# A change to a kernel

A Trainium2 kernel in raw Bass. Each change is traced through the code before it is run; then its result is given, and at the end why.

## The inputs

From the reference program:

~~~python
kernel_name = 'mk_xattn_seq_d1_seqx_r2_13e2b8'
_drawn_inputs = setup_inputs
def setup_inputs(seed: int=0):
    np.random.seed(seed)
    _w = jnp.asarray
    def _rec_inputs():
        import jax
        import jax.numpy as jnp
        _rk = jax.random.key(seed)
        x = -0.0002928 + 1 * jax.random.normal(jax.random.fold_in(_rk, 1), (8, 1024, 512), jnp.float32)
        _lenS = 1024 - jax.random.randint(jax.random.fold_in(_rk, 7), (8,), 0, max(1, 1024 // 4) + 1, jnp.int32)
        _lenS2 = 64 - jax.random.randint(jax.random.fold_in(_rk, 8), (8,), 0, max(1, 64 // 4) + 1, jnp.int32)
        _ctx_1024P = jax.random.normal(jax.random.fold_in(_rk, 11), (8, 16, 512), jnp.float32)
        _ctx_1024c = jax.random.dirichlet(jax.random.fold_in(_rk, 511), 0.3 * jnp.ones((16,), jnp.float32), (8, 64))
        _ctx_1024t = jnp.einsum('bsk,bkd->bsd', _ctx_1024c, _ctx_1024P)
        _ctx_1024t = _ctx_1024t * jax.lax.rsqrt(jnp.mean(jnp.square(_ctx_1024t)) + 1e-12) * 0.953939
        ctx_1024 = -1.39393e-06 + 0.999914 * (_ctx_1024t + 0.3 * jax.random.normal(jax.random.fold_in(_rk, 611), (8, 64, 512), jnp.float32))
        return (x, ctx_1024)
    x, ctx_1024 = _rec_inputs()
    def _L0_xattn_setup():
        import jax, jax.numpy as jnp
        import numpy as np
        D_MODEL = 512
        NUM_HEADS = 16
        D_K = D_MODEL // NUM_HEADS
        LN_EPS = 1e-05
        key = jax.random.key(seed)
        ks = jax.random.split(key, 9)
        B, S = (2, 1024)
        scale = 1.0 / np.sqrt(D_MODEL)
        return {'query': jax.random.normal(ks[0], (B, S, D_MODEL), jnp.float32), 'key': jax.random.normal(ks[1], (B, S, D_MODEL), jnp.float32), 'value': jax.random.normal(ks[2], (B, S, D_MODEL), jnp.float32), 'w_q': jax.random.normal(ks[3], (D_MODEL, D_MODEL), jnp.float32) * scale, 'w_k': jax.random.normal(ks[4], (D_MODEL, D_MODEL), jnp.float32) * scale, 'w_v': jax.random.normal(ks[5], (D_MODEL, D_MODEL), jnp.float32) * scale, 'w_o': jax.random.normal(ks[6], (D_MODEL, D_MODEL), jnp.float32) * scale, 'b_o': jnp.zeros((D_MODEL,), jnp.float32), 'ln_gamma': jnp.ones((D_MODEL,), jnp.float32), 'ln_beta': jnp.zeros((D_MODEL,), jnp.float32)}
    _L0_xattn_all = _L0_xattn_setup()
    _L0_xattn_in = {k: v for k, v in _L0_xattn_all.items() if k in ('w_q', 'w_k', 'w_v', 'w_o', 'b_o', 'ln_gamma', 'ln_beta')}
    del _L0_xattn_all
    return {'x': x, 'ctx_1024': ctx_1024, 'L0_xattn_w_q': _L0_xattn_in['w_q'], 'L0_xattn_w_k': _L0_xattn_in['w_k'], 'L0_xattn_w_v': _L0_xattn_in['w_v'], 'L0_xattn_w_o': _L0_xattn_in['w_o'], 'L0_xattn_b_o': _L0_xattn_in['b_o'], 'L0_xattn_ln_gamma': _L0_xattn_in['ln_gamma'], 'L0_xattn_ln_beta': _L0_xattn_in['ln_beta']}
def setup_inputs(seed=0):
    import zlib
    import numpy as np
    out = dict(_drawn_inputs(seed))
    spreads = {'L0_xattn_b_o': (0.0, 0.1),
     'L0_xattn_ln_gamma': (1.0, 0.2),
     'L0_xattn_ln_beta': (0.0, 0.1)}
    factors = {}
    for name, (base, spread) in spreads.items():
        noise = np.random.default_rng([zlib.crc32(name.encode()), seed]).standard_normal(out[name].shape)
        drawn = base * np.exp(spread * noise) if base else spread * noise
        out[name] = jnp.asarray(drawn.astype(out[name].dtype))
    for name, factor in factors.items():
        out[name] = (out[name] * factor).astype(out[name].dtype)
    return out
~~~

## The kernel

This version passes the check below. Parts that the changes do not touch are left out, as marked.

~~~python
from contextlib import ExitStack
import concourse.bass as bass
from concourse import mybir
def cross_attention_kernel(nc, xT, x, ctxT, wqT, wkT, wvT, woT, b_o, gamma, beta, out):
    fp32, fp32r = mybir.dt.float32, mybir.dt.float32r
    ALU, ACT, AX = mybir.AluOpType, mybir.ActivationFunctionType, mybir.AxisListType
    P = 128
    DM, ROWS = xT.shape
    CTX_ROWS = ctxT.shape[1]
    BATCHES, HEADS = 8, 16
    KEYS = CTX_ROWS // BATCHES
    DK = DM // HEADS
    KT = DM // P
    CHUNK = 512
    CHUNKS = ROWS // CHUNK
    G = KT
    SLOTS = CHUNKS * G
    TILES = ROWS // P
    PER_BATCH = SLOTS // BATCHES
    OUT_LAG = 7
    SPLIT_AHEAD = 5
    BY_VECTOR = (57, 58, 61, 63)
    WARM = 10
    SCALE = float(DK) ** -0.5
    EPS = 1e-5
    assert CHUNKS == 2 * BATCHES and 2 * KEYS == P and KT * P == DM and TILES == SLOTS and DK == 32
    def wait(eng, sem, value):
        if value > 0:
            eng.wait_ge(sem, value)
# ... lines 30 to 32 left out
    with ExitStack() as ctx:
        def sb(name, shape, dt, stack=ctx):
            return stack.enter_context(nc.sbuf_tensor(name, shape, dt))
        def sem(name):
            return ctx.enter_context(nc.semaphore(name))
        def tiled(names, dt, stack=ctx):
            return [sb(name, [P, KT, DM], dt, stack) for name in names]
# ... lines 40 to 43 left out
            wv_lo, wv_hi = tiled(("wv_lo", "wv_hi"), fp32r, first)
        z, y = (sb(n, [P, 4, DM], fp32) for n in ("z", "y"))
        wq_hi, wo_hi = tiled(("wq_hi", "wo_hi"), fp32r)
        keys_hi, keys_lo = (sb(n, [P, BATCHES, G, KEYS], fp32r) for n in ("keys_hi", "keys_lo"))
        values = sb("values", [P, BATCHES, G, 2, DK], fp32)
        ones = sb("ones", [P, DK], fp32)
        kbd_hi, kbd_lo = sb("kbd_hi", [P, 2, G, P], fp32r), sb("kbd_lo", [P, 2, G, P], fp32r)
        gamma_row, beta_row, bias_row = (sb(n, [P, DM], fp32) for n in ("gamma_row", "beta_row", "bias_row"))
        signs = sb("signs", [P, 2, KEYS], fp32)
        select = sb("select", [P, P], fp32r)
        xT_raw = sb("xT_raw", [P, KT, CHUNK], fp32)
        x_hi, x_lo = sb("x_hi", [P, 2, KT, CHUNK], fp32r), sb("x_lo", [P, 2, KT, CHUNK], fp32r)
        q_hi, q_lo = sb("q_hi", [P, 2, CHUNK], fp32r), sb("q_lo", [P, 2, CHUNK], fp32r)
        turned = sb("turned", [P, 2 * CHUNK], fp32)
        max_rows = sb("max_rows", [P, 2, CHUNK], fp32r)
        probs = sb("probs", [P, 2, 2, CHUNK], fp32)
# ... lines 60 to 75 left out
        def ps(name, banks):
            return ctx.enter_context(nc.psum_tensor(name, [P, banks, 512], fp32))
        ps_s, ps_q, ps_o = ps("ps_s", 6), ps("ps_q", 1), ps("ps_o", 1)
        def scores(n):
            return ps_s[:, 2 * (n % 3):2 * (n % 3) + 2, :]
        def context_and_sums(n):
            return scores(n)
# ... lines 83 to 86 left out
        def by_scalar(i):
            return i - sum(d < i for d in BY_VECTOR)
# ... lines 89 to 94 left out
        y_stored = [sem(f"y_stored{s}") for s in range(4)]
        keys_zeroed, consts_done, ones_done = sem("keys_zeroed"), sem("consts_done"), sem("ones_done")
        select_filled = sem("select_filled")
        first_keys_hi_done, first_keys_lo_done = sem("first_keys_hi_done"), sem("first_keys_lo_done")
        keys_product, keys_hi_done, keys_lo_done = sem("keys_product"), sem("keys_hi_done"), sem("keys_lo_done")
        values_product, even_values_done, odd_values_done = (
            sem("values_product"), sem("even_values_done"), sem("odd_values_done"))
        kbd_filled = [sem(f"kbd_filled{s}") for s in range(2)]
        ctx_hi_done, wk_hi_done, wq_hi_done, wv_hi_done, wo_hi_done = (
            sem(f"{n}_hi_done") for n in ("ctx", "wk", "wq", "wv", "wo"))
        ctx_lo_done, wk_lo_done, wq_lo_done, wv_lo_done, wo_lo_done = (
            sem(f"{n}_lo_done") for n in ("ctx", "wk", "wq", "wv", "wo"))
        x_hi_done, x_lo_done = sem("x_hi_done"), sem("x_lo_done")
        q_product, q_hi_done, q_lo_done = sem("q_product"), sem("q_hi_done"), sem("q_lo_done")
        scores_done, turned_done, half_max_done = sem("scores_done"), sem("turned_done"), sem("half_max_done")
        upper_max_done, row_max_done, max_hi_done = sem("upper_max_done"), sem("row_max_done"), sem("max_hi_done")
        max_lo_done, max_turned_done = sem("max_lo_done"), sem("max_turned_done")
# ... lines 112 to 114 left out
        c_product, log_sum_done, inverse_done, c_raw_done = (
            sem(n) for n in ("c_product", "log_sum_done", "inverse_done", "c_raw_done"))
# ... lines 117 to 122 left out
        mean_negated_done = sem("mean_negated_done")
        def key_blocks(t, s, j):
            return t[DK * j:DK * (j + 1), s, :, KEYS * (j % 2):KEYS * (j % 2 + 1)]
        def fill_keys(queue, b, part, j):
            t, bd = ((keys_hi, kbd_hi), (keys_lo, kbd_lo))[part]
            queue.dma_start(key_blocks(bd, b % 2, j).bitcast(fp32), t[DK * j:DK * (j + 1), b, :, :].bitcast(fp32)
                            ).then_inc(kbd_filled[b % 2], 16)
        def projected_values(parity, head):
            return ps_o[KEYS * parity:KEYS * (parity + 1), 0, :].rearrange(
                "k (g p h d) -> k g p h d", g=G, p=2, h=2)[:, :, :, head, :]
        block = ctx.enter_context(nc.Block())
        @block.sync
        def _(sp):
            def load(raw, k, src, loaded):
                sp.dma_start(raw[:, k, :], src[k, :, :]).then_inc(loaded[k], 16)
# ... lines 138 to 159 left out
            def load_x(i):
                wait(sp, z_done, i - 7)
                sp.dma_start(x_raw[:, i % 8, :], x[P * i:P * (i + 1), :]).then_inc(x_loaded[i % 8], 16)
            def fill_max_rows(n):
                sp.wait_ge(max_turned_done, n + 1)
                wait(sp, shifted_done, n - 1)
                for row in (0, 64):
                    sp.dma_start(max_rows[row:row + 8, n % 2, :].bitcast(fp32).rearrange("p (b j) -> p b j", j=32),
                                 max_turned[:, n % 2, :]).then_inc(max_rows_filled[n % 2], 16)
            def load_ahead(t):
                u = t + SPLIT_AHEAD + 3
                if u < SLOTS:
                    sp.wait_ge(x_lo_done, u - KT + 1)
                    load_xT(u)
            def next_keys(t):
                b, r = t // PER_BATCH + 1, t % PER_BATCH
                if b < BATCHES and r < 4:
                    if r == 0:
                        wait(sp, scores_done, t)
                    for f in (2 * r, 2 * r + 1):
                        fill_keys(sp, b, f // 4, f % 4)
            def store(i):
                if i in BY_VECTOR:
                    sp.wait_ge(last_y_done, BY_VECTOR.index(i) + 1)
                else:
                    sp.wait_ge(y_done, by_scalar(i) + 1)
                sp.dma_start(out[P * i:P * (i + 1), :], y[:, i % 4, :]).then_inc(y_stored[i % 4], 16)
            for quadrant, head in enumerate((0, 2, 1, 3)):
                sp.dma_start(wo_raw[DK * quadrant:DK * (quadrant + 1), :, :],
                             woT.rearrange("(k h d) n -> h d k n", k=KT, h=4)[head, :, :, :]).then_inc(wo_loaded, 16)
            sp.dma_start(bias_row[:, :], b_o.partition_broadcast(P)).then_inc(bias_loaded, 16)
            for row, src in ((gamma_row, gamma), (beta_row, beta)):
                sp.dma_start(row[:, :], src.partition_broadcast(P)).then_inc(gains_loaded, 16)
            for i in range(4):
                load_x(i)
            sp.wait_ge(keys_zeroed, 4)
            sp.wait_ge(keys_lo_done, G)
            for t in range(OUT_LAG):
                fill_max_rows(t)
                load_ahead(t)
# ... lines 200 to 208 left out
                fill_max_rows(t - 1)
                next_keys(t)
            fill_max_rows(SLOTS - 1)
            for i in (55, 56, 57, 58, 59, 60, 61, 63, 62):
                store(i)
            for s in range(4):
                sp.wait_ge(y_stored[s], 16 * TILES // 4)
        @block.tensor
        def _(pe):
            def three_passes(dst, pairs, first=True, last=True):
                passes = [p for (l_hi, l_lo), (r_hi, r_lo) in pairs
                          for p in ((l_lo, r_hi), (l_hi, r_lo), (l_hi, r_hi))]
# ... lines 221 to 223 left out
                return mm
            pe.wait_ge(keys_zeroed, 1)
            for _ in range(WARM):
                nc.tensor.matmul(ps_s[:, 5, :], kbd_hi[:, 0, 0, :], kbd_hi[:, 0, :, :], start=True, stop=True)
            for k in range(KT):
                pe.wait_ge(ctx_lo_done, k + 1)
                pe.wait_ge(wk_lo_done, k + 1)
                for g in range(G):
# ... lines 232 to 234 left out
                                      first=(k == 0), last=(k == KT - 1))
                    if k == KT - 1:
                        mm.then_inc(keys_product, 1)
            def project_queries(n):
                c, g = divmod(n, G)
                wait(pe, q_lo_done, n)
                if g == 0 and c > 0:
                    pe.wait_ge(x_lo_done, KT * (c + 1))
                for k in range(KT):
                    if n == 0:
                        pe.wait_ge(x_lo_done, k + 1)
                        pe.wait_ge(wq_lo_done, k + 1)
                    mm = three_passes(ps_q[:, 0, :], [
                        ((wq_hi[:, k, g * P:(g + 1) * P], wq_lo[:, k, g * P:(g + 1) * P]),
                         (x_hi[:, c % 2, k, :], x_lo[:, c % 2, k, :]))], first=(k == 0), last=(k == KT - 1))
                mm.then_inc(q_product, 1)
            def project_values(b2, ks):
# ... lines 252 to 260 left out
                                      first=(k == 0), last=(k == KT - 1))
                if ks[-1] == KT - 1:
                    mm.then_inc(values_product, 1)
            def score(n, steps=range(3)):
                b, g, s = n // PER_BATCH, n % G, n % 2
                if steps[0] == 0:
                    wait(pe, q_lo_done, n + 1)
                    if n == 0:
                        pe.wait_ge(first_keys_hi_done, 4)
                        pe.wait_ge(first_keys_lo_done, 4)
                    elif n % PER_BATCH == 0:
                        pe.wait_ge(kbd_filled[b % 2], 16 * 8 * ((b + 1) // 2))
                    wait(pe, c_raw_done, n - 2)
                passes = ((kbd_lo, q_hi), (kbd_hi, q_lo), (kbd_hi, q_hi))
                for step in steps:
                    lhs, rhs = passes[step]
                    for pair in range(2):
                        rows = slice(64 * pair, 64 * (pair + 1))
                        mm = nc.tensor.matmul(scores(n)[:, pair, :], lhs[rows, b % 2, g, :], rhs[rows, s, :],
                                              start=(step == 0), stop=(step == 2))
                if steps[-1] == 2:
                    mm.then_inc(scores_done, 1)
            def subtract_max(n):
                if n == 0:
                    pe.wait_ge(select_filled, 16 * 8)
                pe.wait_ge(max_rows_filled[n % 2], 32 * (n // 2 + 1))
                for pair in range(2):
                    rows = slice(64 * pair, 64 * (pair + 1))
                    mm = nc.tensor.matmul(scores(n)[:, pair, :], select[rows, :], max_rows[rows, n % 2, :],
                                          start=False, stop=True, skip_group_check=True)
                mm.then_inc(shifted_done, 1)
            def combine_values(n):
                b, g = n // PER_BATCH, n % G
                pe.wait_ge(exp_done, n + 1)
                if n == 0:
                    pe.wait_ge(ones_done, 1)
                if n % PER_BATCH == 0:
                    pe.wait_ge(odd_values_done if b % 2 else even_values_done, 2 * (b // 2 + 1))
                for what in range(2):
                    for pair in range(2):
                        for head in range(2):
                            rows, col = slice(64 * head, 64 * (head + 1)), 64 * (what ^ head) + 32 * pair
                            mm = nc.tensor.matmul(context_and_sums(n)[col:col + DK, what, :],
                                                  ones[rows, :] if what else values[rows, b, g, pair, :],
                                                  probs[rows, n % 2, pair, :], start=True, stop=True)
                mm.then_inc(c_product, 1)
            def project_output(i, ks=range(KT)):
                c, t = divmod(i, G)
                rows = slice(t * P, (t + 1) * P)
                if ks[0] == 0:
                    if i == TILES - OUT_LAG:
                        pe.wait_ge(q_lo_done, SLOTS)
                    elif i >= TILES - 2:
                        pe.wait_ge(c_raw_done, 62)
                    elif i < TILES - OUT_LAG:
                        pe.wait_ge(z_done, i)
# ... lines 317 to 328 left out
            def project_both(n, i, second):
                qc, g = divmod(n, G)
                oc, t = divmod(i, G)
                lower, upper = slice(0, 64), slice(64, 128)
                dims, tile = slice(g * P, (g + 1) * P), slice(t * P, (t + 1) * P)
                w, x_ = (wq_hi, wq_lo), (x_hi, x_lo)
                cx, wo = (c_hi[oc % 2], c_lo[oc % 2]), (wo_hi, wo_lo)
                def query(half, k, step):
                    l, r = ((1, 0), (0, 1), (0, 0))[step]
                    return nc.tensor.matmul(ps_q[:, 0, :], w[l][half, k, dims], x_[r][half, qc % 2, k, :],
                                            start=(half is lower and k == 0 and step == 0),
                                            stop=(half is upper and k == KT - 1 and step == 2))
                def output(half, k, step):
                    l, r = ((1, 0), (0, 1), (0, 0))[step]
                    return nc.tensor.matmul(ps_o[:, 0, :], cx[l][half, k, tile], wo[r][half, k, :],
                                            start=(half is upper and k == 0 and step == 0),
                                            stop=(half is lower and k == KT - 1 and step == 2))
                if not second:
                    if i == 0:
                        pe.wait_ge(wo_lo_done, KT)
                        pe.wait_ge(even_values_done, 2 * KT)
                        pe.wait_ge(odd_values_done, 2 * KT)
                    wait(pe, z_done, i)
                    wait(pe, q_lo_done, n)
                    for k in range(KT):
                        if t == 0:
                            pe.wait_ge(c_lo_done, G * oc + k + 1)
                        if g == 0:
                            pe.wait_ge(x_lo_done, KT * qc + k + 1)
                        for step in range(3):
                            query(lower, k, step)
                            mm = output(upper, k, step)
                    mm.then_inc(first_halves_done, 1)
                else:
                    pe.wait_ge(first_halves_done, i + 1)
                    for k in range(KT):
                        for step in range(3):
                            mm_q, mm_o = query(upper, k, step), output(lower, k, step)
                            if k == KT - 1 and step == 2:
                                mm_q.then_inc(q_product, 1)
                                mm_o.then_inc(o_product, 1)
# ... lines 370 to 386 left out
            for t in range(OUT_LAG, SLOTS - 1):
                project_both(t + 1, t - OUT_LAG, False)
                subtract_max(t - 2)
                score(t, range(1))
                project_both(t + 1, t - OUT_LAG, True)
                score(t, range(1, 3))
                combine_values(t - 2)
            subtract_max(61)
            project_output(56, range(KT))
# ... lines 396 to 413 left out
        def _(act):
            nc.scalar.preload_act_table_set("natural_log_exp_and_others")
            def to_hi(dst, src):
                return nc.scalar.activation(dst, src, ACT.Copy)
            def split_hi(hi, raw, k, loaded, done):
                act.wait_ge(loaded[k], 16)
                to_hi(hi[:, k, :], raw[:, k, :]).then_inc(done, 1)
            def split_x(u):
                c, k = divmod(u, KT)
                act.wait_ge(xT_loaded[k], 16 * (c + 1))
                if k == 0:
                    wait(act, q_product, KT * (c - 1))
                to_hi(x_hi[:, c % 2, k, :], xT_raw[:, k, :]).then_inc(x_hi_done, 1)
            def even_values(b2):
                act.wait_ge(values_product, b2 + 1)
                for head in range(2):
                    to_hi(values[64 * head:64 * (head + 1), 2 * b2, :, :, :], projected_values(0, head)
                          ).then_inc(even_values_done, 1)
            def queries_to_hi(n):
                wait(act, scores_done, n - 1)
                act.wait_ge(q_product, n + 1)
                to_hi(q_hi[:, n % 2, :], ps_q[:, 0, :]).then_inc(q_hi_done, 1)
            def negate_max(n):
                act.wait_ge(row_max_done, n + 1)
                wait(act, max_turned_done, n)
                nc.scalar.activation(max_hl[:, 1, :], max_hl[:, 0, :].bitcast(fp32), ACT.Identity, scale=-1.0
                                     ).then_inc(max_hi_done, 1)
            def log_sums(n):
                act.wait_ge(c_product, n + 1)
                wait(act, c_raw_done, n)
                nc.scalar.activation(inverse[0:64, :], context_and_sums(n)[64:128, 1, :], ACT.Ln)
                nc.scalar.activation(inverse[64:128, :], context_and_sums(n)[0:64, 1, :], ACT.Ln).then_inc(log_sum_done, 1)
            def invert_sums(n):
                act.wait_ge(log_sum_done, n + 1)
                nc.scalar.activation(inverse[:, :], inverse[:, :], ACT.Exp, scale=-1.0).then_inc(inverse_done, 1)
            def context_to_hi(n):
                c, g = divmod(n, G)
                if n == 0:
                    act.wait_ge(keys_product, G)
                if n == G:
                    act.wait_ge(values_product, KT)
                if g == 0:
                    wait(act, o_product, G * (c - 1))
                act.wait_ge(c_raw_done, n + 1)
                to_hi(c_hi[c % 2][:, g, :], c_raw[:, :]).then_inc(c_hi_done, 1)
            def invert_deviation(i):
                s = i % 8
                act.wait_ge(mean_var_done, i + 1)
                wait(act, normed_done, i - 7)
                nc.scalar.activation(log_var[:, s:s + 1], mean_var[:, s, 1:2], ACT.Ln, bias=eps_column[:, :]
                                     ).then_inc(log_var_done, 1)
                act.wait_ge(log_var_done, i + 1)
                nc.scalar.activation(rstd[:, s:s + 1], log_var[:, s:s + 1], ACT.Exp, scale=-0.5
                                     ).then_inc(rstd_done, 1)
            def normalise(i):
                s, c = i % 4, i % 8
                act.wait_ge(shift_done, by_scalar(i) + 1)
                wait(act, y_stored[s], 16 * (i // 4))
                nc.scalar.activation(y[:, s, :], z[:, s, :], ACT.Identity, bias=shift[:, c:c + 1],
                                     scale=rstd[:, c:c + 1]).then_inc(normed_done, 1)
            def shift_mean(i):
                c = i % 8
                nc.scalar.activation(shift[:, c:c + 1], mean_var[:, c, 0:1], ACT.Identity, scale=-1.0
                                     ).then_inc(mean_negated_done, 1)
                act.wait_ge(mean_negated_done, by_scalar(i) - by_scalar(59) + 1)
                act.wait_ge(rstd_done, i + 1)
                nc.scalar.activation(shift[:, c:c + 1], shift[:, c:c + 1], ACT.Identity, scale=rstd[:, c:c + 1]
                                     ).then_inc(shift_done, 1)
            def exponentiate(n):
                act.wait_ge(shifted_done, n + 1)
                wait(act, c_product, n - 1)
                nc.scalar.activation(probs[:, n % 2, :, :], scores(n), ACT.Exp,
                                     scale=SCALE).then_inc(exp_done, 1)
# ... lines 487 to 490 left out
                split_hi(wq_hi, wq_raw, k, wq_loaded, wq_hi_done)
            for u in range(KT):
                split_x(u)
            for g in range(G):
                act.wait_ge(keys_product, g + 1)
                to_hi(keys_hi[:, :, g, :], ps_s[:, g, :].rearrange("p (b k) -> p b k", k=KEYS)).then_inc(keys_hi_done, 1)
            act.wait_ge(keys_zeroed, 4)
            act.wait_ge(keys_hi_done, G)
            for j in range(4):
                to_hi(key_blocks(kbd_hi, 0, j), keys_hi[DK * j:DK * (j + 1), 0, :, :].bitcast(fp32)
                      ).then_inc(first_keys_hi_done, 1)
            queries_to_hi(0)
            for u in range(KT, SPLIT_AHEAD):
                split_x(u)
            for t in range(OUT_LAG):
# ... lines 506 to 511 left out
                    exponentiate(t - 2)
                if t >= 3:
                    context_to_hi(t - 3)
                    queries_to_hi(t + 1)
                split_x(t + SPLIT_AHEAD)
                if 2 <= t < 2 + KT:
                    if t == 2:
                        act.wait_ge(wo_loaded, 16 * 4)
                    to_hi(wo_hi[:, t - 2, :], wo_raw[:, t - 2, :]).then_inc(wo_hi_done, 1)
                if t < 3:
                    queries_to_hi(t + 1)
                    negate_max(t)
                if t % 2 == 0:
                    even_values(t // 2)
            for t in range(OUT_LAG, SLOTS - 1):
                i = t - OUT_LAG - 1
                if i >= 1:
                    normalise(i - 1)
                log_sums(t - 3)
                invert_sums(t - 3)
                if t + SPLIT_AHEAD < SLOTS:
                    split_x(t + SPLIT_AHEAD)
                negate_max(t - 1)
                exponentiate(t - 2)
                context_to_hi(t - 3)
                if i >= 0:
                    invert_deviation(i)
                queries_to_hi(t + 1)
            normalise(54)
            log_sums(60)
            invert_sums(60)
            exponentiate(61)
            context_to_hi(60)
            invert_deviation(55)
            negate_max(62)
# ... lines 547 to 573 left out
        def _(dve):
            def to_lo(dst, whole, hi):
                return nc.vector.tensor_tensor(dst, whole, hi.bitcast(fp32), ALU.subtract)
            def split_lo(raw, hi, lo, k, hi_done, lo_done):
                dve.wait_ge(hi_done, k + 1)
                to_lo(lo[:, k, :], raw[:, k, :], hi[:, k, :]).then_inc(lo_done, 1)
            def odd_values(b2):
                dve.wait_ge(values_product, b2 + 1)
                for head in range(2):
                    nc.vector.tensor_copy(values[64 * head:64 * (head + 1), 2 * b2 + 1, :, :, :],
                                          projected_values(1, head)).then_inc(odd_values_done, 1)
            def queries_to_lo(n):
                dve.wait_ge(q_hi_done, n + 1)
                to_lo(q_lo[:, n % 2, :], ps_q[:, 0, :], q_hi[:, n % 2, :]).then_inc(q_lo_done, 1)
            for t in (kbd_hi, kbd_lo):
                for half in range(2):
                    nc.vector.memset(t[:, half, :, :].bitcast(fp32), 0.0).then_inc(keys_zeroed, 1)
            for k in range(KT):
                split_lo(ctx_raw, ctx_hi, ctx_lo, k, ctx_hi_done, ctx_lo_done)
                split_lo(wk_raw, wk_hi, wk_lo, k, wk_hi_done, wk_lo_done)
            for k in range(KT):
                split_lo(wq_raw, wq_hi, wq_lo, k, wq_hi_done, wq_lo_done)
            for k in range(KT):
                dve.wait_ge(x_hi_done, k + 1)
                to_lo(x_lo[:, 0, k, :], xT_raw[:, k, :], x_hi[:, 0, k, :]).then_inc(x_lo_done, 1)
            for g in range(G):
                dve.wait_ge(keys_hi_done, g + 1)
                to_lo(keys_lo[:, :, g, :], ps_s[:, g, :].rearrange("p (b k) -> p b k", k=KEYS), keys_hi[:, :, g, :]
                      ).then_inc(keys_lo_done, 1)
            for j in range(4):
                dims = slice(DK * j, DK * (j + 1))
                to_lo(key_blocks(kbd_lo, 0, j), ps_s[dims, 0:G, 0:KEYS], keys_hi[dims, 0, :, :]
                      ).then_inc(first_keys_lo_done, 1)
            queries_to_lo(0)
            def turn_scores(n):
                dve.wait_ge(scores_done, n + 1)
                nc.vector.transpose(turned[:, :], scores(n).rearrange("p b r -> p (b r)")
                                    ).then_inc(turned_done, 1)
            def half_maxima(n):
                dve.wait_ge(turned_done, n + 1)
                nc.vector.tensor_reduce(half_max[:, 0, :], turned[:, :].rearrange("p (b i) -> p b i", i=32),
                                        axis=AX.X, op=ALU.max).then_inc(half_max_done, 1)
            def fold_halves(n):
                dve.wait_ge(half_max_done, n + 1)
                if n == 0:
                    dve.wait_ge(consts_done, 1)
                for first in (0, 64):
                    nc.vector.tensor_reduce(half_max[first:first + 32, 1, :],
                                            half_max[first + 32:first + 64, 0, :].unsqueeze(2),
                                            axis=AX.X, op=ALU.max).then_inc(upper_max_done, 1)
                dve.wait_ge(upper_max_done, 2 * (n + 1))
                wait(dve, max_hi_done, n)
                nc.vector.tensor_reduce(max_hl[:, 0, :].bitcast(fp32), half_max[:, :, :].rearrange("p h b -> p b h"),
                                        axis=AX.X, op=ALU.max).then_inc(row_max_done, 1)
            def turn_max(n):
                dve.wait_ge(max_hi_done, n + 1)
                for first in (0, 64):
                    nc.vector.tensor_reduce(max_hl[first + 32:first + 64, 1, :].bitcast(fp32),
                                            max_hl[first:first + 32, :, :].bitcast(fp32).rearrange("p h b -> p b h"),
                                            axis=AX.X, op=ALU.add).then_inc(max_lo_done, 1)
                dve.wait_ge(max_lo_done, 2 * (n + 1))
                if n >= 2:
                    dve.wait_ge(max_rows_filled[n % 2], 32 * (n // 2))
                nc.vector.transpose(max_turned[:, n % 2, :], max_hl[:, 1, :].bitcast(fp32)).then_inc(max_turned_done, 1)
            def divide(n):
                dve.wait_ge(inverse_done, n + 1)
                wait(dve, c_lo_done, n)
                nc.vector.tensor_tensor(c_raw[:, :], context_and_sums(n)[:, 0, :], inverse[:, :], ALU.mult).then_inc(c_raw_done, 1)
            def add_residual(i):
                dve.wait_ge(o_product, i + 1)
                dve.wait_ge(x_biased, i + 1)
                if i - 4 in BY_VECTOR:
                    dve.wait_ge(last_scaled_done, BY_VECTOR.index(i - 4) + 1)
                elif i >= 4:
                    dve.wait_ge(normed_done, by_scalar(i - 4) + 1)
                nc.vector.tensor_tensor(z[:, i % 4, :], out_bank(i), x_raw[:, i % 8, :], ALU.add).then_inc(z_done, 1)
            def statistics(i):
                dve.wait_ge(z_done, i + 1)
                nc.vector.bn_stats(stats[:, i % 8, :], z[:, i % 4, :]).then_inc(stats_done, 1)
                dve.wait_ge(stats_done, i + 1)
                wait(dve, shift_done, i - 7)
                nc.vector.bn_aggr(mean_var[:, i % 8, :], stats[:, i % 8, :]).then_inc(mean_var_done, 1)
# ... lines 656 to 672 left out
            for t in range(OUT_LAG):
                if t >= 4:
                    turn_max(t - 1)
                if t >= 3:
                    divide(t - 3)
                    queries_to_lo(t + 1)
                turn_scores(t)
                if t == OUT_LAG - 1:
                    odd_values(t // 2)
                half_maxima(t)
                fold_halves(t)
                if t < 3:
                    queries_to_lo(t + 1)
                    turn_max(t)
                if t % 2 == 0 and t < OUT_LAG - 1:
                    odd_values(t // 2)
            for t in range(OUT_LAG, SLOTS - 2):
                i = t - OUT_LAG
                if i >= 1:
                    turn_scores(t - 1)
                    half_maxima(t - 1)
                divide(t - 3)
                if i >= 1:
                    fold_halves(t - 1)
                    statistics(i - 1)
                turn_max(t - 1)
                add_residual(i)
                queries_to_lo(t + 1)
            turn_scores(61)
            half_maxima(61)
            divide(59)
            fold_halves(61)
            turn_max(61)
            statistics(54)
            add_residual(55)
            queries_to_lo(63)
            statistics(55)
            turn_scores(62)
            divide(60)
# ... lines 712 to 747 left out
        def _(pool):
# ... lines 749 to 761 left out
            def split_x(u):
                c, k = divmod(u, KT)
                pool.wait_ge(x_hi_done, u + 1)
                if u == KT:
                    pool.wait_ge(x_lo_done, KT)
                nc.gpsimd.tensor_tensor(x_lo[:, c % 2, k, :], xT_raw[:, k, :],
                                        x_hi[:, c % 2, k, :].bitcast(fp32), ALU.subtract).then_inc(x_lo_done, 1)
            def context_to_lo(n):
                c, g = divmod(n, G)
                pool.wait_ge(c_hi_done, n + 1)
                nc.gpsimd.tensor_tensor(c_lo[c % 2][:, g, :], c_raw[:, :], c_hi[c % 2][:, g, :].bitcast(fp32),
                                        ALU.subtract).then_inc(c_lo_done, 1)
            def add_bias(i):
                if i == 0:
                    pool.wait_ge(bias_loaded, 16)
                pool.wait_ge(x_loaded[i % 8], 16 * (i // 8 + 1))
                nc.gpsimd.tensor_tensor(x_raw[:, i % 8, :], x_raw[:, i % 8, :], bias_row[:, :], ALU.add
                                        ).then_inc(x_biased, 1)
            def shift_mean(i):
                s = i % 8
                pool.wait_ge(rstd_done, i + 1)
                wait(pool, normed_done, i - 7)
                nc.gpsimd.tensor_scalar(shift[:, s:s + 1], mean_var[:, s, 0:1], rstd[:, s:s + 1], -1.0,
                                        ALU.mult, ALU.mult).then_inc(shift_done, 1)
            def scale(i):
                s = i % 4
                if i == 0:
                    pool.wait_ge(gains_loaded, 32)
                pool.wait_ge(normed_done, by_scalar(i) + 1)
                nc.gpsimd.tensor_tensor(y[:, s, :], y[:, s, :], gamma_row[:, :], ALU.mult).then_inc(scaled_done, 1)
                pool.wait_ge(scaled_done, by_scalar(i) + 1)
                nc.gpsimd.tensor_tensor(y[:, s, :], y[:, s, :], beta_row[:, :], ALU.add).then_inc(y_done, 1)
# ... lines 794 to 807 left out
            for t in range(OUT_LAG, SLOTS - 1):
                i = t - OUT_LAG - 1
                if i >= 1:
                    scale(i - 1)
                if t + SPLIT_AHEAD < SLOTS:
                    split_x(t + SPLIT_AHEAD)
                add_bias(t - 1)
                context_to_lo(t - 3)
                if i >= 0:
                    shift_mean(i)
            scale(54)
# ... lines 819 to 829 left out
def kernel(x, ctx_1024, L0_xattn_w_q, L0_xattn_w_k, L0_xattn_w_v, L0_xattn_w_o, L0_xattn_b_o,
# ... lines 831 to 835 left out
    rows = x.reshape(-1, x.shape[-1])
# ... lines 837 to 844 left out
    args = [nc.dram_tensor(name, a.shape, mybir.dt.from_np(a.dtype), kind="ExternalInput").ap()
            for name, a in arrays.items()]
    out = nc.dram_tensor("out", rows.shape, mybir.dt.from_np(rows.dtype), kind="ExternalOutput").ap()
# ... lines 848 to 851 left out
~~~

## The check

Each version is built for the chip and then run in the instruction-level simulator with its race detector on. The run must end, and the outputs must be finite and agree with the reference within bounds. A version can fail by a data race, a semaphore race, a deadlock, NaN or inf, wrong values, a read of memory that it has not written, or a refusal by the build. The simulator fills memory that was never written with NaN and refuses most reads of bytes that still belong to an earlier tile.

## Change 1, to the kernel above

~~~diff
--- before.py
+++ after.py
@@ -20,7 +20,7 @@
     OUT_LAG = 7
     SPLIT_AHEAD = 5
     BY_VECTOR = (57, 58, 61, 63)
-    WARM = 10
+    WARM = 5
     SCALE = float(DK) ** -0.5
     EPS = 1e-5
     assert CHUNKS == 2 * BATCHES and 2 * KEYS == P and KT * P == DM and TILES == SLOTS and DK == 32
@@ -44,16 +44,16 @@
             wv_lo, wv_hi = tiled(("wv_lo", "wv_hi"), fp32r, first)
         z, y = (sb(n, [P, 4, DM], fp32) for n in ("z", "y"))
         wq_hi, wo_hi = tiled(("wq_hi", "wo_hi"), fp32r)
-        keys_hi, keys_lo = (sb(n, [P, BATCHES, G, KEYS], fp32r) for n in ("keys_hi", "keys_lo"))
+        keys = sb("keys", [P, BATCHES, G, KEYS], fp32)
         values = sb("values", [P, BATCHES, G, 2, DK], fp32)
         ones = sb("ones", [P, DK], fp32)
-        kbd_hi, kbd_lo = sb("kbd_hi", [P, 2, G, P], fp32r), sb("kbd_lo", [P, 2, G, P], fp32r)
+        kbd = sb("kbd", [P, 2, G, P], fp32)
         gamma_row, beta_row, bias_row = (sb(n, [P, DM], fp32) for n in ("gamma_row", "beta_row", "bias_row"))
         signs = sb("signs", [P, 2, KEYS], fp32)
         select = sb("select", [P, P], fp32r)
         xT_raw = sb("xT_raw", [P, KT, CHUNK], fp32)
         x_hi, x_lo = sb("x_hi", [P, 2, KT, CHUNK], fp32r), sb("x_lo", [P, 2, KT, CHUNK], fp32r)
-        q_hi, q_lo = sb("q_hi", [P, 2, CHUNK], fp32r), sb("q_lo", [P, 2, CHUNK], fp32r)
+        q = sb("q", [P, 2, CHUNK], fp32)
         turned = sb("turned", [P, 2 * CHUNK], fp32)
         max_rows = sb("max_rows", [P, 2, CHUNK], fp32r)
         probs = sb("probs", [P, 2, 2, CHUNK], fp32)
@@ -95,8 +95,8 @@
         y_stored = [sem(f"y_stored{s}") for s in range(4)]
         keys_zeroed, consts_done, ones_done = sem("keys_zeroed"), sem("consts_done"), sem("ones_done")
         select_filled = sem("select_filled")
-        first_keys_hi_done, first_keys_lo_done = sem("first_keys_hi_done"), sem("first_keys_lo_done")
-        keys_product, keys_hi_done, keys_lo_done = sem("keys_product"), sem("keys_hi_done"), sem("keys_lo_done")
+        first_keys_even_done, first_keys_odd_done = sem("first_keys_even_done"), sem("first_keys_odd_done")
+        keys_product, even_keys_done, odd_keys_done = sem("keys_product"), sem("even_keys_done"), sem("odd_keys_done")
         values_product, even_values_done, odd_values_done = (
             sem("values_product"), sem("even_values_done"), sem("odd_values_done"))
         kbd_filled = [sem(f"kbd_filled{s}") for s in range(2)]
@@ -105,7 +105,7 @@
         ctx_lo_done, wk_lo_done, wq_lo_done, wv_lo_done, wo_lo_done = (
             sem(f"{n}_lo_done") for n in ("ctx", "wk", "wq", "wv", "wo"))
         x_hi_done, x_lo_done = sem("x_hi_done"), sem("x_lo_done")
-        q_product, q_hi_done, q_lo_done = sem("q_product"), sem("q_hi_done"), sem("q_lo_done")
+        q_product, q_copied = sem("q_product"), sem("q_copied")
         scores_done, turned_done, half_max_done = sem("scores_done"), sem("turned_done"), sem("half_max_done")
         upper_max_done, row_max_done, max_hi_done = sem("upper_max_done"), sem("row_max_done"), sem("max_hi_done")
         max_lo_done, max_turned_done = sem("max_lo_done"), sem("max_turned_done")
@@ -123,10 +123,8 @@
         mean_negated_done = sem("mean_negated_done")
         def key_blocks(t, s, j):
             return t[DK * j:DK * (j + 1), s, :, KEYS * (j % 2):KEYS * (j % 2 + 1)]
-        def fill_keys(queue, b, part, j):
-            t, bd = ((keys_hi, kbd_hi), (keys_lo, kbd_lo))[part]
-            queue.dma_start(key_blocks(bd, b % 2, j).bitcast(fp32), t[DK * j:DK * (j + 1), b, :, :].bitcast(fp32)
-                            ).then_inc(kbd_filled[b % 2], 16)
+        def fill_keys(queue, b, j):
+            queue.dma_start(key_blocks(kbd, b % 2, j), keys[DK * j:DK * (j + 1), b, :, :]).then_inc(kbd_filled[b % 2], 16)
         def projected_values(parity, head):
             return ps_o[KEYS * parity:KEYS * (parity + 1), 0, :].rearrange(
                 "k (g p h d) -> k g p h d", g=G, p=2, h=2)[:, :, :, head, :]
@@ -176,8 +174,7 @@
                 if b < BATCHES and r < 4:
                     if r == 0:
                         wait(sp, scores_done, t)
-                    for f in (2 * r, 2 * r + 1):
-                        fill_keys(sp, b, f // 4, f % 4)
+                    fill_keys(sp, b, r)
             def store(i):
                 if i in BY_VECTOR:
                     sp.wait_ge(last_y_done, BY_VECTOR.index(i) + 1)
@@ -192,8 +189,9 @@
                 sp.dma_start(row[:, :], src.partition_broadcast(P)).then_inc(gains_loaded, 16)
             for i in range(4):
                 load_x(i)
-            sp.wait_ge(keys_zeroed, 4)
-            sp.wait_ge(keys_lo_done, G)
+            sp.wait_ge(keys_zeroed, 2)
+            sp.wait_ge(even_keys_done, G // 2)
+            sp.wait_ge(odd_keys_done, G // 2)
             for t in range(OUT_LAG):
                 fill_max_rows(t)
                 load_ahead(t)
@@ -209,7 +207,7 @@
                 fill_max_rows(t - 1)
                 next_keys(t)
             fill_max_rows(SLOTS - 1)
-            for i in (55, 56, 57, 58, 59, 60, 61, 63, 62):
+            for i in (55, 56, 57, 58, 59, 60, 61, 62, 63):
                 store(i)
             for s in range(4):
                 sp.wait_ge(y_stored[s], 16 * TILES // 4)
@@ -224,7 +222,7 @@
                 return mm
             pe.wait_ge(keys_zeroed, 1)
             for _ in range(WARM):
-                nc.tensor.matmul(ps_s[:, 5, :], kbd_hi[:, 0, 0, :], kbd_hi[:, 0, :, :], start=True, stop=True)
+                nc.tensor.matmul(ps_s[:, 5, :], kbd[:, 0, 0, :], kbd[:, 0, :, :], start=True, stop=True)
             for k in range(KT):
                 pe.wait_ge(ctx_lo_done, k + 1)
                 pe.wait_ge(wk_lo_done, k + 1)
@@ -235,9 +233,11 @@
                                       first=(k == 0), last=(k == KT - 1))
                     if k == KT - 1:
                         mm.then_inc(keys_product, 1)
+            def queries_left(n):
+                wait(pe, q_copied, n + 1)
             def project_queries(n):
                 c, g = divmod(n, G)
-                wait(pe, q_lo_done, n)
+                queries_left(n - 1)
                 if g == 0 and c > 0:
                     pe.wait_ge(x_lo_done, KT * (c + 1))
                 for k in range(KT):
@@ -261,25 +261,20 @@
                                       first=(k == 0), last=(k == KT - 1))
                 if ks[-1] == KT - 1:
                     mm.then_inc(values_product, 1)
-            def score(n, steps=range(3)):
+            def score(n):
                 b, g, s = n // PER_BATCH, n % G, n % 2
-                if steps[0] == 0:
-                    wait(pe, q_lo_done, n + 1)
-                    if n == 0:
-                        pe.wait_ge(first_keys_hi_done, 4)
-                        pe.wait_ge(first_keys_lo_done, 4)
-                    elif n % PER_BATCH == 0:
-                        pe.wait_ge(kbd_filled[b % 2], 16 * 8 * ((b + 1) // 2))
-                    wait(pe, c_raw_done, n - 2)
-                passes = ((kbd_lo, q_hi), (kbd_hi, q_lo), (kbd_hi, q_hi))
-                for step in steps:
-                    lhs, rhs = passes[step]
-                    for pair in range(2):
-                        rows = slice(64 * pair, 64 * (pair + 1))
-                        mm = nc.tensor.matmul(scores(n)[:, pair, :], lhs[rows, b % 2, g, :], rhs[rows, s, :],
-                                              start=(step == 0), stop=(step == 2))
-                if steps[-1] == 2:
-                    mm.then_inc(scores_done, 1)
+                wait(pe, q_copied, n + 1)
+                if n == 0:
+                    pe.wait_ge(first_keys_even_done, 2)
+                    pe.wait_ge(first_keys_odd_done, 2)
+                elif n % PER_BATCH == 0:
+                    pe.wait_ge(kbd_filled[b % 2], 16 * 4 * ((b + 1) // 2))
+                wait(pe, c_raw_done, n - 2)
+                for pair in range(2):
+                    dims = slice(64 * pair, 64 * (pair + 1))
+                    mm = nc.tensor.matmul(scores(n)[:, pair, :], kbd[dims, b % 2, g, :], q[dims, s, :],
+                                          start=True, stop=True)
+                mm.then_inc(scores_done, 1)
             def subtract_max(n):
                 if n == 0:
                     pe.wait_ge(select_filled, 16 * 8)
@@ -309,7 +304,7 @@
                 rows = slice(t * P, (t + 1) * P)
                 if ks[0] == 0:
                     if i == TILES - OUT_LAG:
-                        pe.wait_ge(q_lo_done, SLOTS)
+                        queries_left(SLOTS - 1)
                     elif i >= TILES - 2:
                         pe.wait_ge(c_raw_done, 62)
                     elif i < TILES - OUT_LAG:
@@ -349,7 +344,7 @@
                         pe.wait_ge(even_values_done, 2 * KT)
                         pe.wait_ge(odd_values_done, 2 * KT)
                     wait(pe, z_done, i)
-                    wait(pe, q_lo_done, n)
+                    queries_left(n - 1)
                     for k in range(KT):
                         if t == 0:
                             pe.wait_ge(c_lo_done, G * oc + k + 1)
@@ -387,9 +382,8 @@
             for t in range(OUT_LAG, SLOTS - 1):
                 project_both(t + 1, t - OUT_LAG, False)
                 subtract_max(t - 2)
-                score(t, range(1))
+                score(t)
                 project_both(t + 1, t - OUT_LAG, True)
-                score(t, range(1, 3))
                 combine_values(t - 2)
             subtract_max(61)
             project_output(56, range(KT))
@@ -429,10 +423,10 @@
                 for head in range(2):
                     to_hi(values[64 * head:64 * (head + 1), 2 * b2, :, :, :], projected_values(0, head)
                           ).then_inc(even_values_done, 1)
-            def queries_to_hi(n):
+            def copy_queries(n):
                 wait(act, scores_done, n - 1)
                 act.wait_ge(q_product, n + 1)
-                to_hi(q_hi[:, n % 2, :], ps_q[:, 0, :]).then_inc(q_hi_done, 1)
+                nc.scalar.activation(q[:, n % 2, :], ps_q[:, 0, :], ACT.Copy).then_inc(q_copied, 1)
             def negate_max(n):
                 act.wait_ge(row_max_done, n + 1)
                 wait(act, max_turned_done, n)
@@ -491,15 +485,17 @@
                 split_hi(wq_hi, wq_raw, k, wq_loaded, wq_hi_done)
             for u in range(KT):
                 split_x(u)
-            for g in range(G):
+            for g in range(0, G, 2):
                 act.wait_ge(keys_product, g + 1)
-                to_hi(keys_hi[:, :, g, :], ps_s[:, g, :].rearrange("p (b k) -> p b k", k=KEYS)).then_inc(keys_hi_done, 1)
-            act.wait_ge(keys_zeroed, 4)
-            act.wait_ge(keys_hi_done, G)
-            for j in range(4):
-                to_hi(key_blocks(kbd_hi, 0, j), keys_hi[DK * j:DK * (j + 1), 0, :, :].bitcast(fp32)
-                      ).then_inc(first_keys_hi_done, 1)
-            queries_to_hi(0)
+                nc.scalar.activation(keys[:, :, g, :], ps_s[:, g, :].rearrange("p (b k) -> p b k", k=KEYS), ACT.Copy
+                                     ).then_inc(even_keys_done, 1)
+            act.wait_ge(keys_zeroed, 1)
+            act.wait_ge(even_keys_done, 2)
+            act.wait_ge(odd_keys_done, 2)
+            for j in (0, 2):
+                nc.scalar.activation(key_blocks(kbd, 0, j), keys[DK * j:DK * (j + 1), 0, :, :], ACT.Copy
+                                     ).then_inc(first_keys_even_done, 1)
+            copy_queries(0)
             for u in range(KT, SPLIT_AHEAD):
                 split_x(u)
             for t in range(OUT_LAG):
@@ -512,34 +508,34 @@
                     exponentiate(t - 2)
                 if t >= 3:
                     context_to_hi(t - 3)
-                    queries_to_hi(t + 1)
+                    copy_queries(t + 1)
                 split_x(t + SPLIT_AHEAD)
                 if 2 <= t < 2 + KT:
                     if t == 2:
                         act.wait_ge(wo_loaded, 16 * 4)
                     to_hi(wo_hi[:, t - 2, :], wo_raw[:, t - 2, :]).then_inc(wo_hi_done, 1)
                 if t < 3:
-                    queries_to_hi(t + 1)
+                    copy_queries(t + 1)
                     negate_max(t)
                 if t % 2 == 0:
                     even_values(t // 2)
             for t in range(OUT_LAG, SLOTS - 1):
                 i = t - OUT_LAG - 1
+                log_sums(t - 3)
+                invert_sums(t - 3)
                 if i >= 1:
                     normalise(i - 1)
-                log_sums(t - 3)
-                invert_sums(t - 3)
                 if t + SPLIT_AHEAD < SLOTS:
                     split_x(t + SPLIT_AHEAD)
+                exponentiate(t - 2)
                 negate_max(t - 1)
-                exponentiate(t - 2)
                 context_to_hi(t - 3)
+                copy_queries(t + 1)
                 if i >= 0:
                     invert_deviation(i)
-                queries_to_hi(t + 1)
-            normalise(54)
             log_sums(60)
             invert_sums(60)
+            normalise(54)
             exponentiate(61)
             context_to_hi(60)
             invert_deviation(55)
@@ -582,12 +578,8 @@
                 for head in range(2):
                     nc.vector.tensor_copy(values[64 * head:64 * (head + 1), 2 * b2 + 1, :, :, :],
                                           projected_values(1, head)).then_inc(odd_values_done, 1)
-            def queries_to_lo(n):
-                dve.wait_ge(q_hi_done, n + 1)
-                to_lo(q_lo[:, n % 2, :], ps_q[:, 0, :], q_hi[:, n % 2, :]).then_inc(q_lo_done, 1)
-            for t in (kbd_hi, kbd_lo):
-                for half in range(2):
-                    nc.vector.memset(t[:, half, :, :].bitcast(fp32), 0.0).then_inc(keys_zeroed, 1)
+            for half in range(2):
+                nc.vector.memset(kbd[:, half, :, :], 0.0).then_inc(keys_zeroed, 1)
             for k in range(KT):
                 split_lo(ctx_raw, ctx_hi, ctx_lo, k, ctx_hi_done, ctx_lo_done)
                 split_lo(wk_raw, wk_hi, wk_lo, k, wk_hi_done, wk_lo_done)
@@ -596,15 +588,15 @@
             for k in range(KT):
                 dve.wait_ge(x_hi_done, k + 1)
                 to_lo(x_lo[:, 0, k, :], xT_raw[:, k, :], x_hi[:, 0, k, :]).then_inc(x_lo_done, 1)
-            for g in range(G):
-                dve.wait_ge(keys_hi_done, g + 1)
-                to_lo(keys_lo[:, :, g, :], ps_s[:, g, :].rearrange("p (b k) -> p b k", k=KEYS), keys_hi[:, :, g, :]
-                      ).then_inc(keys_lo_done, 1)
-            for j in range(4):
-                dims = slice(DK * j, DK * (j + 1))
-                to_lo(key_blocks(kbd_lo, 0, j), ps_s[dims, 0:G, 0:KEYS], keys_hi[dims, 0, :, :]
-                      ).then_inc(first_keys_lo_done, 1)
-            queries_to_lo(0)
+            for g in range(1, G, 2):
+                dve.wait_ge(keys_product, g + 1)
+                nc.vector.tensor_copy(keys[:, :, g, :], ps_s[:, g, :].rearrange("p (b k) -> p b k", k=KEYS)
+                                      ).then_inc(odd_keys_done, 1)
+            dve.wait_ge(even_keys_done, 2)
+            dve.wait_ge(odd_keys_done, 2)
+            for j in (1, 3):
+                nc.vector.tensor_copy(key_blocks(kbd, 0, j), keys[DK * j:DK * (j + 1), 0, :, :]
+                                      ).then_inc(first_keys_odd_done, 1)
             def turn_scores(n):
                 dve.wait_ge(scores_done, n + 1)
                 nc.vector.transpose(turned[:, :], scores(n).rearrange("p b r -> p (b r)")
@@ -675,14 +667,12 @@
                     turn_max(t - 1)
                 if t >= 3:
                     divide(t - 3)
-                    queries_to_lo(t + 1)
                 turn_scores(t)
                 if t == OUT_LAG - 1:
                     odd_values(t // 2)
                 half_maxima(t)
                 fold_halves(t)
                 if t < 3:
-                    queries_to_lo(t + 1)
                     turn_max(t)
                 if t % 2 == 0 and t < OUT_LAG - 1:
                     odd_values(t // 2)
@@ -690,22 +680,21 @@
                 i = t - OUT_LAG
                 if i >= 1:
                     turn_scores(t - 1)
-                    half_maxima(t - 1)
                 divide(t - 3)
                 if i >= 1:
+                    half_maxima(t - 1)
                     fold_halves(t - 1)
+                turn_max(t - 1)
+                if i >= 1:
                     statistics(i - 1)
-                turn_max(t - 1)
                 add_residual(i)
-                queries_to_lo(t + 1)
             turn_scores(61)
+            divide(59)
             half_maxima(61)
-            divide(59)
             fold_halves(61)
             turn_max(61)
             statistics(54)
             add_residual(55)
-            queries_to_lo(63)
             statistics(55)
             turn_scores(62)
             divide(60)
@@ -811,8 +800,8 @@
                     scale(i - 1)
                 if t + SPLIT_AHEAD < SLOTS:
                     split_x(t + SPLIT_AHEAD)
+                context_to_lo(t - 3)
                 add_bias(t - 1)
-                context_to_lo(t - 3)
                 if i >= 0:
                     shift_mean(i)
             scale(54)
~~~

### Trace

1. Hunks in order.
- `WARM` goes 10→5.
- `keys_hi/lo`, `kbd_hi/lo` and `q_hi/lo` (fp32r pairs) become single fp32 `keys`, `kbd`, `q`.
- Semaphores become `first_keys_even/odd_done`, `even/odd_keys_done`, `q_copied`.
- `fill_keys` moves one block, four per batch. `next_keys` issues one per trip.
- SP start waits become `keys_zeroed` 2 and even/odd 2 each. Final stores go 62, 63.
- PE: warm matmuls read `kbd`, `queries_left` replaces `q_lo_done` waits, and `score` is one fp32 pass, whole, before the second half of `project_both`.
- ACT: `copy_queries`, even `g` key copies, blocks j=0,2, loop reordered.
- DVE: one memset per half, odd `g` copies, blocks j=1,3, no query work, `half_maxima`/`statistics` moved.
- Pool: `context_to_lo` precedes `add_bias`.

2. Space and operands. Three tensors replace six of the same widths, so SBUF use falls. `kbd` and `q` are both fp32 in `score`, as `ones`/`probs` are in `combine_values`. Output is 512 fp32, one bank. The Trainium skill's PSUM page allows at most one bank per matmul and lets ScalarE and VectorE read PSUM, which covers the copies from `ps_q` and `ps_s`. `subtract_max` stays fp32r with `start=False` on banks that `start=True, stop=True` just covered over all 128 output partitions and 512 columns; the written bits are set, so it adds.

3. Key copies. PE finishes bank g and increments `keys_product` to g+1. ACT reads bank 0 at value 1 and bank 2 at 3; DVE reads bank 1 at 2 and bank 3 at 4. At value 1 PE is writing bank 1 while ACT reads bank 0, so banks differ. Every bank is complete when read.

4. Does anyone read `keys` before it is whole? ACT waits `even_keys_done, 2` and `odd_keys_done, 2` before j=0,2; DVE waits the same before j=1,3; SP waits both as well. G//2 = 2 matches increments at g=0,2 and g=1,3. Closed.

5. Is half 0 of `kbd` ordered for memset, warm reads and block writes? PE waits `keys_zeroed, 1` before warming. ACT's and DVE's block writes follow `keys_product` values incremented by later PE matmuls, which complete in program order after the warm ones. That chain also orders DVE's memset before its own copies. ACT writes partitions 0–31 and 64–95, DVE 32–63 and 96–127: disjoint. Half 1 is filled by SP after `keys_zeroed, 2`.

6. Is `score(0)` allowed to overwrite banks 0–1? It waits for two even and two odd first-block increments, each issued after waits for all four bank reads. Banks 2–3 for `score(1)` are covered by the same waits.

7. Refills. PER_BATCH = 64/8 = 8. At t=0..3, b=1 gets four DMAs: 64. PE at n=8 waits 16·4·((1+1)//2) = 64. At n=16, b=2 waits 64 on semaphore 0, filled at t=8..11 after `scores_done` 8. At n=24, b=3 waits 128. At n=56, b=7 waits 256, from b=1,3,5,7. The full total is needed each time, and the next refill of a half starts only after the scores that used it, so no shared count can be satisfied early.

8. Queries. `copy_queries(n)` waits `scores_done` n−1, so `score(n-2)` has left `q[:, n%2]`, and `q_product` n+1. The next writer of `ps_q`, `project_queries(n)` or `project_both(n,…)`, waits via `queries_left(n - 1)` for `q_copied` ≥ n. The last, `queries_left(SLOTS - 1)`, wants 64; copies run 0 at the start, then 1..7, then 8..63 from t=7..62: 64. DVE no longer reads `ps_q` here, so one reader is enough.

9. Does whole `score(t)` before the second halves close a cycle? It needs `q_copied` t+1, given by ACT trip t−1, and `c_raw_done` t−2, from `divide(t-3)` in DVE trip t. That divide needs `inverse_done` t−2, now first in ACT trip t, whose `log_sums(t-3)` needs `combine_values(t-3)` from PE trip t−1. No cycle.

10. ACT's new order. `normalise(t-9)` needs `shift_mean(t-9)`, Pool trip t−1, after ACT's `invert_deviation(t-9)` at t−1. `exponentiate(t-2)` needs `subtract_max(t-2)`, which needs `turn_max(t-2)` from DVE trip t−1, fed by `negate_max(t-2)` in ACT trip t−1. That `negate_max` now sits behind `exponentiate(t-3)`, which needs only `subtract_max(t-3)` at PE t−1. `negate_max(t-1)` needs `fold_halves(t-1)`, which needs `scores_done` t and the divide. `copy_queries(t+1)` needs `q_product` t+2: PE trip t second half, whose c_lo need reaches at most t−3 and x_lo need at most t+5, both from Pool trip t−1. `invert_deviation(t-8)` needs `statistics(t-8)`, in DVE trip t after `turn_max(t-1)`, whose input ACT issued already. At t=7, `row_max_done` 7 comes from the prologue. No cycle.

11. DVE hazards. `turn_scores(n)` overwrites `turned` after `fold_halves(n-1)` waited on `half_max_done`. `half_maxima(n)` overwrites `half_max` after `turn_max(n-1)` waited on `max_hi_done`, itself after the final reduce. `divide` waits `c_lo_done, n`. Pool's moved `context_to_lo` waits `c_hi_done`, so both readers of `c_raw` are covered. `statistics(i-1)` still waits for z and precedes `add_residual(i)`.

12. PSUM slots. `score(t)` takes slot t%3 while `exponentiate(t-2)` and `turn_scores(t-1)` use the other two, and `combine_values(t-2)` waits `exp_done`. The two 64-row score tiles write different banks, avoiding the Trainium skill's row-tile hazard.

13. Tail. DVE's loop ends at t=61; the tail does 61, divide 59, statistics 54, residual 55. ACT does `log_sums(60)` before `normalise(54)`, which needs Pool's `shift_mean(54)` from trip 62. Stores: 62 wants `y_done` 59+1 = 60, 63 wants `last_y_done` 4; nothing printed waits for store 63 before 62 is made. `finish`, `scale_centred`, `out_bank` and parts of `project_output`, `project_values` are left out and stay unjudged.

14. Values. Scores use unsplit fp32 keys and queries, so no correction term is missing; the max is taken from the same scores, and ACT.Copy preserves the fp32 values.

15. No fault found. The riskiest new access is the single copy of `ps_q`, closed by `queries_left(n - 1)`; next is `score(0)` over the key banks, closed by the first-key waits. The forecast is a pass, with residual risk in the unprinted tail.

Verdict before the run: it passes the check (chance of passing: 88 in 100).

### Result

The version passed the check. It also gave the right result on a Trainium2 chip.

## Why change 1 passed

A near version failed with a data race:

~~~text
PsumBankConflict: PSUM bank conflict (core 0): DVE READ(ps_s) and the earlier Activation READ(ps_s) both use PSUM bank 0, partitions 32-63, and nothing orders them: the earlier instruction is Activation instruction #17 and engine DVE is only synchronized with Activation instructions through #16.
Prior Instruction I-5295 : ACT Activation wait:S[keys_product]>=1 out=[dt.float32@keys_set:[[2048, 128], [256, 8], [1, 64]]] in=[dt.float32@ps_s_set:[[3072, 128], [1, 512]], 0, 1, 0] func=ActivationFunctionType.Copy  update:S[even_keys_done]++1
[cut]
~~~

From that version to this one (the hunks that bear on the fault; 2 others are left out):

~~~diff
--- before.py
+++ after.py
@@ -496,7 +491,8 @@
                                      ).then_inc(even_keys_done, 1)
             act.wait_ge(keys_zeroed, 1)
-            act.wait_ge(keys_product, G)
+            act.wait_ge(even_keys_done, 2)
+            act.wait_ge(odd_keys_done, 2)
             for j in (0, 2):
-                nc.scalar.activation(key_blocks(kbd, 0, j), ps_s[DK * j:DK * (j + 1), 0:G, 0:KEYS], ACT.Copy
+                nc.scalar.activation(key_blocks(kbd, 0, j), keys[DK * j:DK * (j + 1), 0, :, :], ACT.Copy
                                      ).then_inc(first_keys_even_done, 1)
             copy_queries(0)
@@ -597,6 +593,8 @@
                 nc.vector.tensor_copy(keys[:, :, g, :], ps_s[:, g, :].rearrange("p (b k) -> p b k", k=KEYS)
                                       ).then_inc(odd_keys_done, 1)
+            dve.wait_ge(even_keys_done, 2)
+            dve.wait_ge(odd_keys_done, 2)
             for j in (1, 3):
-                nc.vector.tensor_copy(key_blocks(kbd, 0, j), ps_s[DK * j:DK * (j + 1), 0:G, 0:KEYS]
+                nc.vector.tensor_copy(key_blocks(kbd, 0, j), keys[DK * j:DK * (j + 1), 0, :, :]
                                       ).then_inc(first_keys_odd_done, 1)
             def turn_scores(n):
~~~

The start-up key blocks were the easiest place to break. ACT copies banks 0 and 2 of `ps_s` while DVE copies banks 1 and 3, so the banks are disjoint. Both engines then build `kbd` from `keys[DK * j:DK * (j + 1), 0, :, :]` in SBUF, after `even_keys_done, 2` and `odd_keys_done, 2`.

The near version read `ps_s[DK * j:DK * (j + 1), 0:G, 0:KEYS]` instead, which spans banks 0 to 3. The message names ACT's g=0 copy (`wait:S[keys_product]>=1`, updating `even_keys_done`) and a DVE read of bank 0, partitions 32-63. The DVE instruction is cut, but it is likely the j=1 block. Its waits on `keys_product` order DVE behind PE, not behind ACT #17.

The rule, in the message and on the PSUM page, is that two engines may not use one bank and quadrant unordered, two reads included. The original kernel had a similar DVE read of banks 0 to G-1, protected by `dve.wait_ge(keys_hi_done, g + 1)`, while ACT's blocks read `keys_hi`.

The same waits also free banks 0-3 before `score(0)` and `score(1)`. `queries_left(n - 1)` protects `ps_q`. This version was right on the chip; for the near version a chip is not run.

The trace in hindsight. Steps 3, 4 and 6 decided it: disjoint banks for the copies, both engines' counts of 2 before the blocks, and those blocks before `score(0)`.

Step 10 is false in "which needs only `subtract_max(t-3)` at PE t−1": `exponentiate(t-3)` also waits for `c_product` at t−4, from `combine_values(t-5)` in PE trip t−3, which is earlier, so no cycle follows.

Step 7's fills for b=1 at t=0..3 rest on prologue calls to `next_keys` that are left out. Step 13 left `finish` and `scale_centred` unjudged. The passing run settles both, and the doubt over the reordered loops, for the simulator; the chip run gave the right result.

To carry over. When PSUM evacuation is split between ScalarE and VectorE, list every bank and quadrant that each engine reads, and check that a wait on the other engine's own completion orders any overlap; a shared wait on the TensorE product does not.
